# A change to a kernel

A Trainium2 kernel in raw Bass. Each change is traced through the code before it is run; then its result is given, and at the end why.

## The inputs

From the reference program:

~~~python
kernel_name = 'mk_decoder_preln_d1_seqx_r8_5eba38'
~~~

The reference program's inputs, by name, type and shape:

~~~text
x: float32 [2, 256, 512]
ctx_4096: float32 [2, 512, 512]
L0_attn_norm_w: float32 [512]
L0_attn_in_proj_w: float32 [18560, 512]
L0_attn_conv_w: float32 [10240, 4]
L0_attn_conv_b: float32 [10240]
L0_attn_dt_bias: float32 [128]
L0_attn_A_log: float32 [128]
L0_attn_Dp: float32 [128]
L0_attn_gnorm_w: float32 [8192]
L0_attn_out_proj_w: float32 [512, 8192]
L0_xattn_x1_scale: float32 [1]
L0_xattn_x1_zp: float32 [1]
L0_xattn_x2_scale: float32 [1]
L0_xattn_x2_zp: float32 [1]
L0_ffn_W: float32 [512, 512]
L0_ffn_b: float32 [512]
L0_ffn_A: float32 [512, 32]
L0_ffn_Bmat: float32 [32, 512]
L0_ffn_LiMEs: float32 [8, 32]
~~~

## The kernel

This version passes the check below. Parts that the changes do not touch are left out, as marked.

~~~python
import concourse.bass as bass
from concourse import mybir
from contextlib import ExitStack
D = 512
B, S = 2, 256
T = B * S
P = 128
TT = T // P
KT = D // P
HEADS, HD, GROUPS = 128, 64, 8
INNER = HEADS * HD
PAIRS = INNER // P
PPG = PAIRS // GROUPS
TAPS = 4
W_IN = 2 * KT * P
W_ALL = W_IN + D
N_PAR = 8
W_ROW = W_ALL + N_PAR
BC_W = 2 * KT * P
BC_ROW = BC_W + 2 * (TAPS + 1)
CTX = 512
EXPERTS, RANK = 8, 32
GATE = RANK + EXPERTS
MJ = S + P
EPS, EPS_RMS, EPS_G = 1e-5, 1e-5, 1e-5
CENTRE = 128.0
ROUND = 1.5 * 2.0 ** 23
OUT_SCALE = 16.0 / RANK
WARM_UP = 40
EARLY = 92
NEVER = -3.0e38
def late(count):
    return not isinstance(count, int) or count > 0
def build(nc, x_d, ctx_d, wdt_d, dtpar_d, normw_d, wmain_d, wbc_d, quant_d, wffn_d, ffnb_d,
          gate_d, bmat_d, limes_d, limest_d, out_d):
    f32, f32r, bf16 = mybir.dt.float32, mybir.dt.float32r, mybir.dt.bfloat16
    ALU, ACT, AX = mybir.AluOpType, mybir.ActivationFunctionType, mybir.AxisListType
    ds = bass.ds
    with ExitStack() as ctx:
        def sb(name, shape, dt=f32):
            return ctx.enter_context(nc.sbuf_tensor(name, shape, dt))
        def sem(name):
            return ctx.enter_context(nc.semaphore(name))
        cs_dram = nc.dram_tensor("cs_rows", [HEADS, T], f32).ap()
# ... lines 45 to 52 left out
        wout_hi = sb("wout_hi", [P, 4, D], f32r)
# ... lines 54 to 123 left out
        def ctxq(n):
            return ctx_raw[:, n - 1, :].bitcast(bf16)[:, 0:D] if n else ctx_first[:]
        def wffn(k, lower):
            if k < 2:
                return (wbc_lo if lower else wbc_hi)[:, k * D:(k + 1) * D]
            return (wffn_lo if lower else wffn_hi)[:, (k - 2) * D:(k - 1) * D]
        ps_out = ctx.enter_context(nc.psum_tensor("ps_out", [P, TT, D], f32))
        ps_h = ctx.enter_context(nc.psum_tensor("ps_h", [P, T], f32))
        ps_z = ctx.enter_context(nc.psum_tensor("ps_z", [P, T], f32))
        ps_y = ctx.enter_context(nc.psum_tensor("ps_y", [P, T], f32))
        ps_t = ctx.enter_context(nc.psum_tensor("ps_t", [P, T], f32))
# ... lines 135 to 143 left out
        pe_hid, pe_gate, pe_bc, pe_cb = sem("pe_hid"), sem("pe_gate"), sem("pe_bc"), sem("pe_cb")
        pe_tr, pe_y, pe_out, pe_ss = sem("pe_tr"), sem("pe_y"), sem("pe_out"), sem("pe_ss")
        act_tap, act_hid, act_gate = sem("act_tap"), sem("act_hid"), sem("act_gate")
        act_tapbc, act_bc, act_exp = sem("act_tapbc"), sem("act_bc"), sem("act_exp")
        act_yhi, act_sq = sem("act_yhi"), sem("act_sq")
        dve_conv, dve_convbc, dve_hiddt = sem("dve_conv"), sem("dve_convbc"), sem("dve_hiddt")
        low_win, low_wout, low_wbc, dve_cb = sem("low_win"), sem("low_wout"), sem("low_wbc"), sem("dve_cb")
        dve_m, dve_v, dve_yg, dve_ylo = sem("dve_m"), sem("dve_v"), sem("dve_yg"), sem("dve_ylo")
        dve_ms, dve_acc = sem("dve_ms"), sem("dve_acc")
        hi_win, pool_wout, hi_wbc = sem("hi_win"), sem("pool_wout"), sem("hi_wbc")
        pool_own, pool_sel = sem("pool_own"), sem("pool_sel")
        pool_sq, pool_rstd = sem("pool_sq"), sem("pool_rstd")
        act_ctx, dve_ctx, dve_half = sem("act_ctx"), sem("dve_ctx"), sem("dve_half")
# ... lines 157 to 166 left out
        def slots(eng, slot):
            for k in range(PPG):
                slot(eng, k, 0, k, True, False)
            with eng.Fori(1, GROUPS - 1) as g:
                for k in range(PPG):
                    slot(eng, PPG * g + k, g, k, False, False)
            for k in range(PPG):
                slot(eng, PPG * (GROUPS - 1) + k, GROUPS - 1, k, False, True)
        block = ctx.enter_context(nc.Block())
        @block.sync
        def _(eng):
# ... lines 178 to 183 left out
            for r in range(4):
                eng.dma_start(w_raw[:, r, :], wmain_d[r]).then_inc(w_in[r], 16)
            eng.dma_start(qpar[:], quant_d.rearrange("a n -> (a n)").partition_broadcast(P)).then_inc(qpar_in, 16)
            eng.dma_start(ctx_raw[:], ctx_d.rearrange("b (k p) d -> p (b k) d", p=P)).then_inc(ctx_in, 16)
            eng.wait_ge(pre_dve, DVE_CS)
            eng.dma_start(cs_dram, csT).then_inc(cs_out, 16)
            eng.wait_ge(cs_out, 16)
            def slot(eng, s, g, k, first, last):
                r = k % 4
                if not (first and k < 4):
                    if late(s - 3):
                        eng.wait_ge(dve_ylo, s - 3)
                    eng.dma_start(w_raw[:, r, :], wmain_d[s]).then_inc(w_in[r], 16)
                if first and k == 1:
                    eng.wait_ge(pre_pe, PE_TOK)
                if late(s - 1):
                    eng.wait_ge(act_exp, s - 1)
                for b in range(B):
                    eng.dma_start(csx[:, k % 2, b, :, 0:S],
                                  cs_dram[ds(2 * s, 2), b * S:(b + 1) * S].unsqueeze(0).broadcast_to([P, 2, S])
                                  ).then_inc(csx_in[k % 2], 16)
                if first and k == 4:
                    eng.dma_start(biasb[:], ffnb_d.rearrange("a n -> (a n)").partition_broadcast(P)).then_inc(ffn_in, 16)
                    eng.dma_start(gate_raw[:], gate_d).then_inc(ffn_in, 16)
                    eng.dma_start(limes[:], limes_d).then_inc(ffn_in, 16)
                    eng.dma_start(limesT[:], limest_d).then_inc(ffn_in, 16)
                if k == 1:
                    eng.wait_ge(act_bc, 2 * g + 2)
                    if last:
                        eng.dma_start(bc_raw[:, 0:BC_W], wffn_d[:, 0:2 * D]).then_inc(bc_in, 16)
                    else:
                        eng.dma_start(bc_raw[:], wbc_d[g + 1]).then_inc(bc_in, 16)
                if last and k == 6:
                    eng.wait_ge(low_wbc, GROUPS + 1)
                    eng.dma_start(bc_raw[:, 0:BC_W], wffn_d[:, 2 * D:]).then_inc(bc_in, 16)
            slots(eng, slot)
            eng.wait_ge(pe_ss, GROUPS)
            eng.dma_start(bmat, bmat_d).then_inc(bmat_in, 16)
            for t in range(TT):
# ... lines 223 to 226 left out
        def _(eng):
# ... lines 228 to 233 left out
            eng.tensor_tensor(rstd[:], ms[:], half_neg[:], ALU.pow).then_inc(pre_pool, 1)
            def split_in(r4, r2):
                eng.tensor_scalar(win_hi[:, r2, :], w_raw[:, r4, 0:W_IN], 1.0, 0.0, ALU.mult,
                                  ALU.add).then_inc(hi_win, 1)
            def split_out(r4):
                eng.tensor_scalar(wout_hi[:, r4, :], w_raw[:, r4, W_IN:W_ALL], 1.0, 0.0,
                                  ALU.mult, ALU.add).then_inc(pool_wout, 1)
            def lower_in(r4, r2, n):
                eng.wait_ge(hi_win, n)
                eng.tensor_tensor(win_lo[:, r2, :], w_raw[:, r4, 0:W_IN], win_hi[:, r2, :].bitcast(f32),
                                  ALU.subtract).then_inc(low_win, 1)
            def lower_out(r4, n):
                eng.wait_ge(pool_wout, n)
                eng.tensor_tensor(wout_lo[:, r4, :], w_raw[:, r4, W_IN:W_ALL], wout_hi[:, r4, :].bitcast(f32),
                                  ALU.subtract).then_inc(low_wout, 1)
            def lower_bc(n):
                eng.wait_ge(hi_wbc, n)
                eng.tensor_tensor(wbc_lo[:], bc_raw[:, 0:BC_W], wbc_hi[:].bitcast(f32),
                                  ALU.subtract).then_inc(low_wbc, 1)
            eng.wait_ge(w_in[0], 16)
            lower_bc(1)
            lower_in(0, 0, 1)
            split_out(0)
            lower_out(0, 1)
            for t in range(TT):
                eng.wait_ge(pre_dve, DVE_RES)
                eng.wait_ge(pre_pe, KT)
                eng.tensor_scalar(acc[:, t, :], acc[:, t, :], resid[:, 0, t:t + 1], resid[:, 1, t:t + 1], ALU.mult,
                                  ALU.add).then_inc(pre_pool, 1)
            eng.wait_ge(w_in[1], 16)
            split_in(1, 1)
            split_out(1)
            lower_in(1, 1, 2)
            lower_out(1, 2)
            def own_sums(s, r2):
                eng.tensor_copy(cs_own[:, r2], cs_tok[:, :, ds(2 * s, 2)]).then_inc(pool_own, 1)
            never = eng.to_reg(NEVER)
            def select(r2):
                blocks = csx[:, r2].rearrange("p b h m -> p (b h) m")
                for to, at in ((0, 0), (S, P)):
                    eng.affine_select(out=blocks[:, :, to:to + P], in_=blocks[:, :, at:at + P],
                                      compare_op=ALU.is_ge, fill=never, base=0, pattern=[[0, 2 * B], [1, P]],
                                      channel_multiplier=-1).then_inc(pool_sel, 1)
            eng.wait_ge(pre_act, ACT_TOK)
            own_sums(0, 0)
            eng.wait_ge(csx_in[0], 32)
            select(0)
            def slot(eng, s, g, k, first, last):
                r2, r4 = k % 2, k % 4
                n4 = (k + 1) % 4
                if first and k == 0:
                    own_sums(1, 1)
                    eng.wait_ge(csx_in[1], 32)
                    select(1)
                    return
                if k == 2 and not first:
                    eng.wait_ge(dve_ms, g)
                    eng.tensor_tensor(rstd[:], ms[:], half_neg[:], ALU.pow).then_inc(pool_rstd, 1)
                if not (last and k == PPG - 1):
                    eng.wait_ge(w_in[n4], 16 * (2 * g + (k + 1) // 4 + 1))
                    if late(s):
                        eng.wait_ge(pe_gate, s)
                    if late(s - 2):
                        eng.wait_ge(pe_out, s - 2)
                if k == 4:
                    eng.wait_ge(bc_in, 16 * (g + 2))
                    eng.wait_ge(pe_bc, 2 * g + 2)
                if not (last and k == PPG - 1):
                    if late(s):
                        eng.wait_ge(act_exp, s)
                    own_sums(s + 1, 1 - r2)
                if not (last and k == PPG - 1):
                    split_in(n4, (k + 1) % 2)
                    split_out(n4)
                    eng.wait_ge(csx_in[1 - r2], 32 * (4 * g + (k + 1) // 2 + 1))
                    lower_in(n4, (k + 1) % 2, s + 2)
                    select(1 - r2)
                    lower_out(n4, s + 2)
                if k == 4:
                    eng.tensor_scalar(wbc_hi[:], bc_raw[:, 0:BC_W], 1.0, 0.0, ALU.mult, ALU.add).then_inc(hi_wbc, 1)
                    lower_bc(g + 2)
                sum_squares(s, g, k, first)
            def sum_squares(s, g, k, first):
                n = (k - 2) % PPG
                gs = g if k >= 2 else g - 1
                if n == 0 or (first and k < 2):
                    return
                eng.wait_ge(act_sq, s - 1)
                if n == 1:
                    if late(gs):
                        eng.wait_ge(pe_ss, gs)
                    eng.tensor_tensor(sqacc[:], sq[:, 0, :], sq[:, 1, :], ALU.add).then_inc(pool_sq, 1)
                else:
                    eng.wait_ge(pool_sq, (PPG - 1) * gs + n - 1)
                    eng.tensor_tensor(sqacc[:], sqacc[:], sq[:, n % 2, :], ALU.add).then_inc(pool_sq, 1)
            slots(eng, slot)
            sum_squares(PAIRS, GROUPS, 0, False)
            eng.wait_ge(dve_ms, GROUPS)
            eng.tensor_tensor(rstd[:, 0:1], ms[:, 0:1], half_neg[:, 0:1], ALU.pow).then_inc(pool_rstd, 1)
            eng.tensor_tensor(rstd[:, 1:TT], ms[:, 1:TT], half_neg[:, 1:TT], ALU.pow).then_inc(pool_rstd, 1)
            def root(r, t):
                eng.wait_ge(ln_var, TT * r + t + 1)
                eng.tensor_tensor(lnr[:, r, t:t + 1], lnv[:, r, t:t + 1], half_neg[:, 0:1],
                                  ALU.pow).then_inc(ln_root, 1)
            def add_bias(t):
                eng.wait_ge(ffn_in, 64)
                eng.wait_ge(ln_out, t + 1)
                eng.tensor_tensor(acc[:, t, :], acc[:, t, :], biasb[:], ALU.add).then_inc(bias_add, 1)
            for r in range(2):
                for t in range(TT):
# ... lines 344 to 347 left out
        def _(eng):
# ... lines 349 to 370 left out
            def tap_bc(which, g, bank, out):
                base = BC_W + which * (TAPS + 1)
                eng.wait_ge(pe_bc, 2 * g + which + 1)
                if late(2 * g):
                    eng.wait_ge(act_bc, 2 * g + which)
                eng.activation(out, bank[:], ACT.Identity, bias=bc_raw[:, base + TAPS:base + TAPS + 1],
                               scale=bc_raw[:, base + TAPS - 1:base + TAPS]).then_inc(act_tapbc, 1)
            def silu_bc(which, g, src):
                eng.wait_ge(dve_convbc, 6 * g + 3 * which + 3)
                if late(2 * g):
                    eng.wait_ge(pe_cb, 2 * g)
                eng.activation(bcT[:, which, :], src, ACT.Silu).then_inc(act_bc, 1)
            def tap(s, g, k):
                r4 = k % 4
                eng.wait_ge(pe_hid, s + 1)
                eng.wait_ge(w_in[r4], 16 * (2 * g + k // 4 + 1))
                if late(s):
                    eng.wait_ge(act_hid, s)
                eng.activation(conv[:], ps_h[:], ACT.Identity, bias=w_raw[:, r4, W_ALL + 4:W_ALL + 5],
                               scale=w_raw[:, r4, W_ALL + 3:W_ALL + 4]).then_inc(act_tap, 1)
            eng.wait_ge(pre_dve, DVE_ONEP)
            eng.activation(logs, onep, ACT.Ln).then_inc(pre_act, 1)
# ... lines 393 to 396 left out
            def slot(eng, s, g, k, first, last):
                if k == 0 and first:
# ... lines 399 to 403 left out
                    silu_bc(1, g, gate[:, 1, :])
                    hidden(s, k)
                    gates(s, k)
                    decays(s, k)
                    return
                if first and k == 1:
                    tap(s, g, k)
                    decays(s, k)
                    scale_context(0)
                    hidden(s, k)
                    gates(s, k)
                    return
                decays(s, k, 0)
                finish_y(s, g, k, first)
                decays(s, k, 1)
                if k == PPG - 1 and not last:
                    tap_bc(0, g + 1, ps_z, conv_bc[:])
                if k == 0:
                    tap_bc(1, g, ps_z, conv_bc[:])
                tap(s, g, k)
                if first:
                    scale_context(k - 1)
                if last and k == 4:
                    scale_context(PPG - 1)
                if k == PPG - 1 and not last:
                    silu_bc(0, g + 1, conv_bc[:])
                if k == 0:
                    silu_bc(1, g, conv_bc[:])
                hidden(s, k)
                gates(s, k)
            def decays(s, k, part=None):
                r2 = k % 2
                if part != 1:
                    eng.wait_ge(pool_own, s + 1)
                    eng.wait_ge(pool_sel, 2 * s + 2)
                    if late(s - 1):
                        eng.wait_ge(pe_y, s - 1)
                for b in range(B) if part is None else (part,):
                    for h in range(2):
                        for t, lo, n in ((2 * b, 0, S), (2 * b + 1, S, P)):
                            done = eng.activation(decay[:, r2, b, h, lo:lo + n], csx[:, r2, b, h, lo:lo + n],
                                                  ACT.Exp, bias=cs_own[:, r2, t, h:h + 1])
                if part != 0:
                    done.then_inc(act_exp, 1)
            def hidden(s, k):
                eng.wait_ge(dve_conv, 3 * s + 3)
                if late(s - 1):
                    eng.wait_ge(dve_v, s - 1)
                eng.activation(hidT[:, k % 2, :], conv[:], ACT.Silu).then_inc(act_hid, 1)
            def gates(s, k):
                eng.wait_ge(pe_gate, s + 1)
                if late(s - 1):
                    eng.wait_ge(dve_yg, s - 1)
                eng.activation(gate[:, k % 2, :], ps_z[:], ACT.Silu).then_inc(act_gate, 1)
            def scale_context(k):
                if k == 0:
                    eng.wait_ge(ctx_in, 16)
                    eng.wait_ge(dve_half, 11)
                eng.activation(ctx_raw[:, k, :], ctx_raw[:, k, :], ACT.Identity, bias=qpar[:, 3:4],
                               scale=qinv[:, 1:2]).then_inc(act_ctx, 1)
            def finish_y(s, g, k, first):
                q2, q4 = k % 2, (k - 2) % 4
                eng.wait_ge(dve_yg, s - 1)
                if late(s - 3):
                    eng.wait_ge(pe_out, s - 3)
                eng.activation(y_hi[:, q2, :], yg[:, q2, :], ACT.Copy,
                               scale=w_raw[:, q4, W_ALL + 6:W_ALL + 7]).then_inc(act_yhi, 1)
                if not (first and k < 4):
                    gs, ks = (g, k - 4) if k >= 4 else (g - 1, k - 4 + PPG)
                    eng.wait_ge(pool_sq, (PPG - 1) * gs + max(ks, 1))
                eng.activation(sq[:, q2, :], yg[:, q2, :], ACT.Square).then_inc(act_sq, 1)
            slots(eng, slot)
            eng.wait_ge(bc_in, 16 * (GROUPS + 2))
            eng.activation(wffn_hi[:], bc_raw[:, 0:BC_W], ACT.Copy).then_inc(ffn_split, 1)
            eng.wait_ge(ffn_in, 64)
            eng.activation(gate_hi[:], gate_raw[:], ACT.Copy).then_inc(gate_split, 1)
            finish_y(PAIRS, GROUPS, 0, False)
            finish_y(PAIRS + 1, GROUPS, 1, False)
            def column_sums(b):
                eng.wait_ge(c_mm, b + 1)
                eng.wait_ge(act_exp, PAIRS)
                eng.activation(ctxsum[0:1, b, :], work[2 + b][0:1, :], ACT.Identity, bias=qcon[0:1, 3:4],
                               scale=qcon[0:1, 0:1]).then_inc(c_sum, 1)
            def scaled(t):
                eng.wait_ge(q_shift, t + 1)
                eng.wait_ge(act_exp, PAIRS)
                eng.activation(qscaled[:, t, :], acc[:, t, :], ACT.Relu, bias=shiftq[:, t:t + 1],
                               scale=lnr[:, 0, t:t + 1]).then_inc(q_scaled, 1)
            def centred(t):
                eng.wait_ge(q_whole, t + 1)
                eng.wait_ge(dve_yg, PAIRS)
                eng.activation(qround[:, t, :], qscaled[:, t, :], ACT.Identity, bias=unround[:]).then_inc(q_round, 1)
            def q_turned(t):
                eng.wait_ge(q_tr, t + 1)
                eng.wait_ge(dve_v, PAIRS)
                eng.activation(qT[:, t, :], ps_out[:, t, :].bitcast(bf16)[:, 0:D], ACT.Copy).then_inc(q_copy, 1)
            def row_sums(t):
                eng.wait_ge(x_mm, t + 1)
                eng.activation(rowsum[:, t:t + 1], ps_out[:, t, D // 2:D // 2 + 1], ACT.Copy,
                               scale=qcon[:, 5:6]).then_inc(r_sum, 1)
            def n_upper(t):
                eng.wait_ge(n_tr, t + 1)
                eng.activation(xT_hi[:, t, :], ps_out[:, t, :], ACT.Copy).then_inc(n_hi, 1)
            def gate_copy(t):
                eng.wait_ge(g_mm, t + 1)
                eng.activation(zh[:, t * P:(t + 1) * P], ps_out[0:GATE, t, 0:P], ACT.Copy).then_inc(g_copy, 1)
# ... lines 510 to 535 left out
            eng.wait_ge(bmat_in, 16)
            eng.wait_ge(dve_ylo, PAIRS)
            eng.wait_ge(out_tile, TT)
            eng.activation(bst[0:RANK, :], bmat, ACT.Copy).then_inc(bst_done, 1)
# ... lines 540 to 550 left out
        def _(eng):
            n_pre = [0]
            def pre(ins):
                n_pre[0] += 1
                ins.then_inc(pre_dve, 1)
# ... lines 556 to 578 left out
            eng.wait_ge(pre_pool, POOL_RSTD)
            pre(eng.tensor_scalar(resid[:, 0, :], rstd[:], 1.0, None, ALU.add))
            pre(eng.scalar_tensor_tensor(out=resid[:, 1, :], in0=mv[:, :, 0], scalar=-1.0, in1=rstd[:],
                                         op0=ALU.mult, op1=ALU.mult))
# ... lines 583 to 590 left out
            eng.wait_ge(pre_act, ACT_SIZE + 1)
            pre(eng.tensor_scalar(onep, expo, 1.0, None, ALU.add))
            assert n_pre[0] == DVE_ONEP
            eng.wait_ge(pre_dve, n_pre[0])
            pre(eng.scalar_tensor_tensor(out=rest, in0=onep, scalar=-1.0, in1=expo, op0=ALU.add, op1=ALU.subtract))
            def convolve(out, src, w, done, count):
                src_b = src.rearrange("p (b t) -> p b t", b=B)
                out_b = out.rearrange("p (b t) -> p b t", b=B)
                for n, back in enumerate((1, 2, 3)):
                    if n:
                        eng.wait_ge(done, count + n)
                    eng.scalar_tensor_tensor(out=out_b[:, :, back:], in0=src_b[:, :, 0:S - back],
                                             scalar=w[:, TAPS - 1 - back:TAPS - back], in1=out_b[:, :, back:],
                                             op0=ALU.mult, op1=ALU.add).then_inc(done, 1)
            def conv_group(which, g, bank, out):
                base = BC_W + which * (TAPS + 1)
                eng.wait_ge(act_tapbc, 2 * g + which + 1)
                convolve(out, bank[:], bc_raw[:, base:base + TAPS], dve_convbc, 6 * g + 3 * which)
# ... lines 609 to 615 left out
            pre(eng.tensor_scalar(expo, dtT, negA[:], -1.0, ALU.mult, ALU.mult))
            eng.wait_ge(pre_dve, n_pre[0])
            for b in range(B):
                pre(eng.tensor_tensor_scan(csT[:, b * S:(b + 1) * S], onesT[:, b * S:(b + 1) * S],
                                           expo[:, b * S:(b + 1) * S], 0.0, ALU.mult, ALU.add))
            assert n_pre[0] == DVE_CS
            conv_group(0, 0, ps_z, conv_bc[:])
            def slot(eng, s, g, k, first, last):
                if not (first and k < 2):
                    combine(s, k)
                if not (first and k == 0):
                    scale_hidden(s, k)
                if k == 2 and not first:
                    add_group(g - 1)
                if not (first and k == 0):
                    mask(s, g, k)
                if not (first and k < 2):
                    lower_y(s, k)
                if k == PPG - 1 and not last:
                    conv_group(0, g + 1, ps_z, conv_bc[:])
                if k == 0 and not first:
                    conv_group(1, g, ps_z, conv_bc[:])
                conv_hidden(s, k)
                if k == 0 and first:
                    conv_group(1, g, ps_y, gate[:, 1, :])
                if k == 0:
                    if late(s):
                        eng.wait_ge(dve_m, s)
                    eng.wait_ge(pe_cb, 2 * g + 1)
                    eng.tensor_copy(cbm[:, 1, :], ps_h[:, 0:MJ]).then_inc(dve_cb, 1)
                    eng.wait_ge(pe_cb, 2 * g + 2)
                    eng.tensor_copy(cbm[:, 0, :], ps_t[:, 0:MJ]).then_inc(dve_cb, 1)
                if k == 1 and not first:
                    mean_squares(g - 1)
                if first and k == 0:
                    constants()
                if first and k >= 2:
                    quantise_context(k - 2)
                if first and k == PPG - 1:
                    eng.wait_ge(pre_pool, POOL_RSTD + TT)
                if last and k in (4, 5):
                    quantise_context(k + 2)
            def mask(s, g, k):
                eng.wait_ge(act_exp, s)
                if k == 1:
                    eng.wait_ge(dve_cb, 2 * g + 2)
                q2 = (k - 1) % 2
                eng.tensor_tensor(decay[:, q2], decay[:, q2], cbm[:].unsqueeze(2).broadcast_to([P, B, 2, MJ]),
                                  ALU.mult).then_inc(dve_m, 1)
            def conv_hidden(s, k):
                eng.wait_ge(act_tap, s + 1)
                convolve(conv[:], ps_h[:], w_raw[:, k % 4, W_ALL:W_ALL + TAPS], dve_conv, 3 * s)
            def constants():
                eng.tensor_copy(identb[:], ident[:]).then_inc(dve_half, 1)
                eng.wait_ge(qpar_in, 16)
                for n in range(2):
                    eng.reciprocal(qinv[:, n:n + 1], qpar[:, 2 * n:2 * n + 1]).then_inc(dve_half, 1)
                    eng.tensor_scalar(qcon[:, n:n + 1], qpar[:, 2 * n + 1:2 * n + 2], -1.0, CENTRE, ALU.mult,
                                      ALU.add).then_inc(dve_half, 1)
                eng.tensor_tensor(qcon[:, 2:3], qpar[:, 0:1], qpar[:, 2:3], ALU.mult).then_inc(dve_half, 1)
                eng.tensor_tensor(qcon[:, 4:5], qpar[:, 0:1], qpar[:, 0:1], ALU.mult).then_inc(dve_half, 1)
                eng.memset(unround[:], -(ROUND + CENTRE)).then_inc(dve_half, 1)
                eng.memset(onesf[:], 1.0).then_inc(dve_half, 1)
                eng.wait_ge(dve_half, 9)
                eng.tensor_scalar(qcon[:, 3:4], qcon[:, 0:1], qcon[:, 1:2], float(CTX), ALU.mult,
                                  ALU.mult).then_inc(dve_half, 1)
                eng.tensor_tensor(qcon[:, 5:6], qcon[:, 1:2], qcon[:, 2:3], ALU.mult).then_inc(dve_half, 1)
            def quantise_context(k):
                x = ctx_raw[:, k, :]
                eng.wait_ge(act_ctx, k + 1)
                eng.tensor_scalar(x, x, 0.0, 255.0, ALU.max, ALU.min).then_inc(dve_ctx, 1)
                eng.wait_ge(dve_ctx, 2 * k + 1)
                eng.tensor_scalar(ctxq(k), x, ROUND, -(ROUND + CENTRE), ALU.add, ALU.add).then_inc(dve_ctx, 1)
            def scale_hidden(s, k):
                q2 = (k - 1) % 2
                eng.wait_ge(pe_tr, s)
                if late(s - 2):
                    eng.wait_ge(pe_y, s - 2)
                own = dt_tok[:, :, ds(2 * (s - 1), 2)].unsqueeze(3).broadcast_to([P, TT, 2, HD])
                eng.tensor_tensor(hid_dt[:, q2].rearrange("p t (h c) -> p t h c", h=2),
                                  ps_t[:].rearrange("p (t h c) -> p t h c", t=TT, h=2), own,
                                  ALU.mult).then_inc(dve_hiddt, 1)
            def combine(s, k):
                q2, q4 = k % 2, (k - 2) % 4
                eng.wait_ge(pe_y, s - 1)
                eng.wait_ge(act_hid, s - 1)
                if late(s - 2):
                    eng.wait_ge(dve_yg, s - 2)
                eng.scalar_tensor_tensor(out=v[:], in0=hidT[:, q2, :], scalar=w_raw[:, q4, W_ALL + 5:W_ALL + 6],
                                         in1=ps_y[:], op0=ALU.mult, op1=ALU.add).then_inc(dve_v, 1)
                eng.wait_ge(act_gate, s - 1)
                if late(s - 3):
                    eng.wait_ge(dve_ylo, s - 3)
                eng.wait_ge(dve_v, s - 1)
                eng.tensor_tensor(yg[:, q2, :], v[:], gate[:, q2, :], ALU.mult).then_inc(dve_yg, 1)
            def lower_y(s, k):
                q2, q4 = k % 2, (k - 2) % 4
                eng.wait_ge(act_yhi, s - 1)
                eng.scalar_tensor_tensor(out=y_lo[:, q2, :], in0=yg[:, q2, :],
                                         scalar=w_raw[:, q4, W_ALL + 6:W_ALL + 7],
                                         in1=y_hi[:, q2, :].bitcast(f32), op0=ALU.mult,
                                         op1=ALU.subtract).then_inc(dve_ylo, 1)
            def mean_squares(g):
                eng.wait_ge(pe_ss, g + 1)
                eng.tensor_scalar(ms[:], ps_t[:, 0:TT], 1.0 / (INNER // GROUPS), EPS_G, ALU.mult,
                                  ALU.add).then_inc(dve_ms, 1)
            def add_group(g):
                eng.wait_ge(pool_rstd, g + 1)
                eng.wait_ge(pe_out, PPG * (g + 1))
                for t in range(TT):
                    add_tile(t)
            def add_tile(t):
                eng.scalar_tensor_tensor(out=acc[:, t, :], in0=ps_out[:, t, :], scalar=rstd[:, t:t + 1],
                                         in1=acc[:, t, :], op0=ALU.mult, op1=ALU.add).then_inc(dve_acc, 1)
# ... lines 730 to 737 left out
            eng.tensor_tensor(wffn_lo[:], bc_raw[:, 0:BC_W], wffn_hi[:].bitcast(f32), ALU.subtract).then_inc(ffn_low, 1)
            eng.wait_ge(pe_ss, GROUPS)
            eng.tensor_reduce(ms[:], ps_h[:, 0:2 * TT].rearrange("p (n t) -> p t n", t=TT), AX.X, ALU.add).then_inc(dve_half, 1)
            eng.wait_ge(dve_half, 12)
            eng.tensor_scalar(ms[:], ms[:], 1.0 / (INNER // GROUPS), EPS_G, ALU.mult, ALU.add).then_inc(dve_ms, 1)
            eng.wait_ge(gate_split, 1)
            eng.tensor_tensor(gate_lo[:], gate_raw[:], gate_hi[:].bitcast(f32), ALU.subtract).then_inc(gate_low, 1)
            def last_group(t):
                eng.wait_ge(out_tile, t + 1)
                eng.wait_ge(pool_rstd, GROUPS + min(t, 1))
                add_tile(t)
                eng.wait_ge(dve_acc, TT * (GROUPS - 1) + t + 1)
            def moments(r, t):
                eng.bn_stats(stats[:, t, :], acc[:, t, :]).then_inc(ln_step, 1)
            def spread(r, t):
                eng.wait_ge(ln_step, 2 * (TT * r + t) + 1)
                eng.bn_aggr(mv[:, t, :], stats[:, t, :]).then_inc(ln_step, 1)
                eng.wait_ge(ln_step, 2 * (TT * r + t) + 2)
                eng.tensor_scalar(lnv[:, r, t:t + 1], mv[:, t, 1:2], EPS, None if r else qcon[:, 4:5], ALU.add,
                                  *(() if r else (ALU.mult,))).then_inc(ln_var, 1)
            def offset(t):
                eng.wait_ge(ln_root, t + 1)
                eng.scalar_tensor_tensor(out=shiftq[:, t:t + 1], in0=mv[:, t, 0:1], scalar=lnr[:, 0, t:t + 1],
                                         in1=qpar[:, 1:2], op0=ALU.mult, op1=ALU.subtract,
                                         reverse1=True).then_inc(q_shift, 1)
            def whole(t):
                eng.wait_ge(q_scaled, t + 1)
                eng.tensor_scalar(qscaled[:, t, :], qscaled[:, t, :], 255.0, ROUND, ALU.min, ALU.add).then_inc(q_whole, 1)
            def cross(t):
                eng.wait_ge(x_mm, t + 1)
                eng.scalar_tensor_tensor(out=acc[:, t, :], in0=work[t][:], scalar=qcon[:, 2:3],
                                         in1=acc[:, t, :], op0=ALU.mult, op1=ALU.add).then_inc(x_add, 1)
                eng.wait_ge(x_add, t + 1)
                moments(1, t)
                spread(1, t)
            def norm(t):
                eng.wait_ge(ln_root, TT + t + 1)
                eng.tensor_scalar(normed[:, t, :], acc[:, t, :], mv[:, t, 0:1], lnr[:, 1, t:t + 1],
                                  ALU.subtract, ALU.mult).then_inc(ln_out, 1)
            def n_lower(t):
                eng.wait_ge(n_hi, t + 1)
                eng.tensor_tensor(xT_lo[:, t, :], ps_out[:, t, :], xT_hi[:, t, :].bitcast(f32),
                                  ALU.subtract).then_inc(n_lo, 1)
# ... lines 781 to 813 left out
            def mix(ins):
                n_mix[0] += 1
                ins.then_inc(mix_dve, 1)
            def settle():
                eng.wait_ge(mix_dve, n_mix[0])
# ... lines 819 to 887 left out
        def _(eng):
            mm = nc.tensor.matmul
            def tr(out, src, n=P):
                return nc.tensor.transpose(out, src, ident[:n, :n])
            def keep_up(bank, n):
                for _ in range(n):
                    mm(bank[:, 0:P], identb[:], identb[:], start=True, stop=True)
# ... lines 895 to 898 left out
            for t in range(TT):
                if t % 2:
                    eng.wait_ge(pre_act, 1 + t // 2 + 1)
                else:
                    eng.wait_ge(pre_dve, DVE_H - 1 + t // 2)
                for k in range(KT):
# ... lines 905 to 907 left out
            def project(out, w_hi, w_lo, done):
                n = 0
                for w, h in ((w_hi, hT_hi), (w_hi, hT_lo), (w_lo, hT_hi)):
                    for k in range(KT):
                        last = mm(out, w[:, k * P:(k + 1) * P], h[:, k, :], start=n == 0, stop=n == 3 * KT - 1)
                        n += 1
                last.then_inc(done, 1)
            eng.wait_ge(pre_dve, DVE_NMR)
            for k in range(KT):
                eng.wait_ge(pre_act, ACT_HT + k + 1)
                mm(ps_t[:], wdt_hi[:, k * P:(k + 1) * P], hT_hi[:, k, :], start=k == 0, stop=False)
                mm(ps_t[:], wdt_lo[:, k * P:(k + 1) * P], hT_hi[:, k, :], start=False, stop=False)
            for k in range(KT):
                eng.wait_ge(pre_dve, DVE_RES + k + 1)
                last = mm(ps_t[:], wdt_hi[:, k * P:(k + 1) * P], hT_lo[:, k, :], start=False, stop=k == KT - 1)
            last.then_inc(pre_pe, 1)
            eng.wait_ge(low_wbc, 1)
            project(ps_z[:], wbc_hi[:, 0:KT * P], wbc_lo[:, 0:KT * P], pe_bc)
            def start_up():
                project(ps_y[:], wbc_hi[:, KT * P:], wbc_lo[:, KT * P:], pe_bc)
                eng.wait_ge(pre_dve, DVE_CS)
                for n, src in enumerate((dtT, csT)):
                    for t in range(TT):
                        last = tr(ps_out[:, n, t * P:(t + 1) * P], src[:, t * P:(t + 1) * P])
                    last.then_inc(pre_pe, 1)
            def slot(eng, s, g, k, first, last):
                r2 = k % 2
                turned = k == 0 or k == PPG - 1 and not last
                eng.wait_ge(low_win, s + 1)
                if late(3 * s):
                    eng.wait_ge(dve_conv, 3 * s)
                if k == 1:
                    eng.wait_ge(dve_cb, 2 * g + 1)
                project(ps_h[:], win_hi[:, r2, 0:KT * P], win_lo[:, r2, 0:KT * P], pe_hid)
                if first and k == 0:
                    start_up()
                if turned and not (first and k == 0):
                    project_out(s, g, k)
                if late(s):
                    eng.wait_ge(act_gate, s)
                if k == 0:
                    eng.wait_ge(dve_convbc, 3 if first else 6 * g + 6)
                if k == PPG - 1 and not last:
                    eng.wait_ge(dve_convbc, 6 * (g + 1) + 3)
                project(ps_z[:], win_hi[:, r2, KT * P:], win_lo[:, r2, KT * P:], pe_gate)
                if not turned and not (first and k < 2):
                    project_out(s, g, k)
                if k == 0:
                    products_of_bc(s, g)
                if k == 1 and not first:
                    sum_channels(s, g - 1)
                if not (first and k == 0):
                    scan_heads(s, k)
                eng.wait_ge(act_hid, s + 1)
                if k == 0:
                    eng.wait_ge(dve_cb, 2 * g + 2)
                if k == 1 and not first:
                    eng.wait_ge(dve_ms, g)
                for t in range(TT):
                    done = tr(ps_t[:, t * P:(t + 1) * P], hidT[:, r2, t * P:(t + 1) * P])
                done.then_inc(pe_tr, 1)
                if k >= PPG - 2 and not last:
                    which = k - (PPG - 2)
                    eng.wait_ge(low_wbc, g + 2)
                    eng.wait_ge(act_gate, s + 1)
                    project(ps_z[:], wbc_hi[:, which * KT * P:(which + 1) * KT * P],
                            wbc_lo[:, which * KT * P:(which + 1) * KT * P], pe_bc)
            def products_of_bc(s, g):
                eng.wait_ge(act_bc, 2 * g + 2)
                eng.wait_ge(dve_conv, 3 * s + 3)
                if late(s):
                    eng.wait_ge(dve_hiddt, s)
                for b, bank in ((1, ps_h), (0, ps_t)):
                    q = b * S
                    mm(bank[:, 0:S], bcT[:, 0, q:q + P], bcT[:, 1, q:q + S], start=True, stop=True)
                    mm(bank[:, S:MJ], bcT[:, 0, q + P:q + S], bcT[:, 1, q + P:q + S], start=True,
                       stop=True).then_inc(pe_cb, 1)
            def scan_heads(s, k):
                q2 = (k - 1) % 2
                eng.wait_ge(dve_hiddt, s)
                eng.wait_ge(dve_m, s)
                if late(s - 1):
                    eng.wait_ge(dve_v, s - 1)
                for b in range(B):
                    for src, lo, n in ((2 * b, 0, S), (2 * b + 1, S, P)):
                        for h in range(2):
                            done = mm(ps_y[h * HD:(h + 1) * HD, (b + 1) * S - n:(b + 1) * S],
                                      hid_dt[:, q2, src, h * HD:(h + 1) * HD], decay[:, q2, b, h, lo:lo + n],
                                      start=lo == 0, stop=lo > 0)
                done.then_inc(pe_y, 1)
            def project_out(s, g, k):
                pair, q2, q4 = (k - 2) % PPG, (k - 2) % 2, (k - 2) % 4
                eng.wait_ge(dve_ylo, s - 1)
                for t in range(TT):
                    if k == 2 and late(TT * g):
                        eng.wait_ge(dve_acc, TT * (g - 1) + t + 1)
                    for n, (y, w) in enumerate(((y_hi, wout_hi), (y_hi, wout_lo), (y_lo, wout_hi))):
                        done = mm(ps_out[:, t, :], y[:, q2, t * P:(t + 1) * P], w[:, q4, :],
                                  start=pair == 0 and n == 0, stop=pair == PPG - 1 and n == 2)
                done.then_inc(pe_out, 1)
            def sum_channels(s, g):
                eng.wait_ge(pool_sq, (PPG - 1) * (g + 1))
                eng.wait_ge(dve_hiddt, s)
                for t in range(TT):
                    done = mm(ps_t[:, t:t + 1], sqacc[:, t * P:(t + 1) * P], ones[:], start=True, stop=True)
                done.then_inc(pe_ss, 1)
            slots(eng, slot)
            scan_heads(PAIRS, 0)
            project_out(PAIRS, GROUPS, 0)
            eng.wait_ge(pool_sq, (PPG - 1) * GROUPS - 1)
            eng.wait_ge(dve_conv, 3 * PAIRS)
            for t in range(TT):
                mm(ps_h[:, t:t + 1], sqacc[:, t * P:(t + 1) * P], ones[:], start=True, stop=True)
            eng.wait_ge(act_sq, PAIRS)
            for t in range(TT):
                done = mm(ps_h[:, TT + t:TT + t + 1], sq[:, (PAIRS - 1) % 2, t * P:(t + 1) * P], ones[:],
                          start=True, stop=True)
            done.then_inc(pe_ss, 1)
            eng.wait_ge(low_wout, PAIRS)
            eng.wait_ge(dve_ylo, PAIRS)
            last2, last4 = (PAIRS - 1) % 2, (PAIRS - 1) % 4
            for t in range(TT):
                mm(ps_out[:, t, :], y_hi[:, last2, t * P:(t + 1) * P], wout_hi[:, last4, :], start=False, stop=False)
                mm(ps_out[:, t, :], y_hi[:, last2, t * P:(t + 1) * P], wout_lo[:, last4, :], start=False, stop=False)
                mm(ps_out[:, t, :], y_lo[:, last2, t * P:(t + 1) * P], wout_hi[:, last4, :], start=False,
                   stop=True).then_inc(out_tile, 1)
            eng.wait_ge(dve_ctx, 2 * PPG)
            eng.wait_ge(dve_v, PAIRS)
            eng.wait_ge(dve_hiddt, PAIRS)
            for b in range(B):
                for k in range(KT):
                    done = mm(work[2 + b][:], onesb[:], ctxq(b * KT + k), start=k == 0, stop=k == KT - 1)
                done.then_inc(c_mm, 1)
            def products(out, lower, upper, t, passes=(0, 1, 2)):
                for n in passes:
                    x, part = ((xT_hi, upper), (xT_hi, lower), (xT_lo, upper))[n]
                    for k in range(KT):
                        mm(out, x[:, t, k * P:(k + 1) * P], part(k), start=n == 0 and k == 0,
                           stop=n == 2 and k == KT - 1)
            def turn_rounded(t):
                eng.wait_ge(q_round, t + 1)
                eng.wait_ge(dve_acc, TT * (GROUPS - 1) + t + 1)
                bank = ps_out[:, t, :].bitcast(bf16)
                for k in range(KT):
                    done = nc.tensor.transpose(bank[:, k * P:(k + 1) * P], qround[:, t, k * P:(k + 1) * P], identb[:])
                done.then_inc(q_tr, 1)
            def cross(t):
                mm(work[t][:], onesf[0:1, :], ctxsum[0:1, t // 2, :], start=True, stop=False)
                eng.wait_ge(q_copy, t + 1)
                for k in range(KT):
                    turned = qT[:, t, k * P:(k + 1) * P]
                    mm(work[t][:], turned, ctxq(t // 2 * KT + k), start=False, stop=k == KT - 1)
                    done = mm(ps_out[:, t, D // 2:D // 2 + 1], turned, onesb[:, 0:1], start=k == 0, stop=k == KT - 1)
                done.then_inc(x_mm, 1)
            def turn_normed(t):
                eng.wait_ge(ln_out, t + 1)
                eng.wait_ge(r_sum, t + 1)
                for k in range(KT):
                    done = tr(ps_out[:, t, k * P:(k + 1) * P], normed[:, t, k * P:(k + 1) * P])
                done.then_inc(n_tr, 1)
            def gate_columns(t):
                eng.wait_ge(n_lo, t + 1)
                eng.wait_ge(gate_low, 1)
                n = 0
                for w, x in ((gate_hi, xT_hi), (gate_hi, xT_lo), (gate_lo, xT_hi)):
                    for k in range(KT):
                        done = mm(ps_out[0:GATE, t, 0:P], w[:, k, :], x[:, t, k * P:(k + 1) * P], start=n == 0,
                                  stop=n == 3 * KT - 1)
                        n += 1
                done.then_inc(g_mm, 1)
            def ffn(t, passes=(0, 1, 2)):
                eng.wait_ge(x_add, t + 1)
                eng.wait_ge(ffn_low, 1)
                eng.wait_ge(low_wbc, GROUPS + 1)
                products(work[t][:], lambda k: wffn(k, True), lambda k: wffn(k, False), t, passes)
            spare = work[3]
# ... lines 1084 to 1137 left out
DVE_VAR = 4 + 2 * TT + 2
DVE_NMR = DVE_VAR + 2
DVE_H = DVE_NMR + TT // 2
DVE_RES = DVE_H + 2
DVE_HT = DVE_RES + KT
DVE_ONEP = DVE_HT + 2
DVE_CS = DVE_ONEP + 4 + B
ACT_HT = 1 + TT // 2
ACT_SIZE = ACT_HT + KT + 2
ACT_TOK = ACT_SIZE + 4
POOL_LNR = 3
POOL_RSTD = POOL_LNR + 1
PE_DT = KT + 1
PE_TOK = PE_DT + 2
MIX_ABS = 3
MIX_SCALES = MIX_ABS + 4
MIX_LOGITS = MIX_SCALES + 3
MIX_THRESH = MIX_LOGITS + 3 + B + 1
MIX_WT = MIX_THRESH + 7
MIX_ZP = MIX_WT + 1
# ... lines 1158 to 1160 left out
    def by_width(w):
        return w.T.reshape(KT, P, -1).transpose(1, 0, 2)
# ... lines 1163 to 1201 left out
def kernel(**inputs):
# ... lines 1203 to 1208 left out
    for name, a in lay_out(inputs).items():
        a = np.ascontiguousarray(a)
        arrays[f"in_{name}"] = a
        args.append(nc.dram_tensor(f"in_{name}", a.shape, mb.dt.from_np(a.dtype), kind="ExternalInput").ap())
    args.append(nc.dram_tensor("out_x", (B, S, D), mb.dt.float32, kind="ExternalOutput").ap())
# ... lines 1214 to 1217 left out
~~~

## The check

Each version is built for the chip and then run in the instruction-level simulator with its race detector on. The run must end, and the outputs must be finite and agree with the reference within bounds. A version can fail by a data race, a semaphore race, a deadlock, NaN or inf, wrong values, a read of memory that it has not written, or a refusal by the build. The simulator fills memory that was never written with NaN and refuses most reads of bytes that still belong to an earlier tile.

## Change 1, to the kernel above

~~~diff
--- before.py
+++ after.py
@@ -193,6 +193,7 @@
                 if not (first and k < 4):
                     if late(s - 3):
                         eng.wait_ge(dve_ylo, s - 3)
+                        eng.wait_ge(low_wout, s - 3)
                     eng.dma_start(w_raw[:, r, :], wmain_d[s]).then_inc(w_in[r], 16)
                 if first and k == 1:
                     eng.wait_ge(pre_pe, PE_TOK)
@@ -262,9 +263,7 @@
                                   ALU.add).then_inc(pre_pool, 1)
             eng.wait_ge(w_in[1], 16)
             split_in(1, 1)
-            split_out(1)
             lower_in(1, 1, 2)
-            lower_out(1, 2)
             def own_sums(s, r2):
                 eng.tensor_copy(cs_own[:, r2], cs_tok[:, :, ds(2 * s, 2)]).then_inc(pool_own, 1)
             never = eng.to_reg(NEVER)
@@ -286,15 +285,15 @@
                     eng.wait_ge(csx_in[1], 32)
                     select(1)
                     return
-                if k == 2 and not first:
+                if k == 3 and not first:
                     eng.wait_ge(dve_ms, g)
                     eng.tensor_tensor(rstd[:], ms[:], half_neg[:], ALU.pow).then_inc(pool_rstd, 1)
                 if not (last and k == PPG - 1):
                     eng.wait_ge(w_in[n4], 16 * (2 * g + (k + 1) // 4 + 1))
                     if late(s):
                         eng.wait_ge(pe_gate, s)
-                    if late(s - 2):
-                        eng.wait_ge(pe_out, s - 2)
+                if late(s - 3):
+                    eng.wait_ge(pe_out, s - 3)
                 if k == 4:
                     eng.wait_ge(bc_in, 16 * (g + 2))
                     eng.wait_ge(pe_bc, 2 * g + 2)
@@ -302,23 +301,23 @@
                     if late(s):
                         eng.wait_ge(act_exp, s)
                     own_sums(s + 1, 1 - r2)
+                sum_squares(s, g, k, first)
                 if not (last and k == PPG - 1):
                     split_in(n4, (k + 1) % 2)
-                    split_out(n4)
                     eng.wait_ge(csx_in[1 - r2], 32 * (4 * g + (k + 1) // 2 + 1))
                     lower_in(n4, (k + 1) % 2, s + 2)
                     select(1 - r2)
-                    lower_out(n4, s + 2)
+                split_out(r4)
+                lower_out(r4, s + 1)
                 if k == 4:
                     eng.tensor_scalar(wbc_hi[:], bc_raw[:, 0:BC_W], 1.0, 0.0, ALU.mult, ALU.add).then_inc(hi_wbc, 1)
                     lower_bc(g + 2)
-                sum_squares(s, g, k, first)
             def sum_squares(s, g, k, first):
-                n = (k - 2) % PPG
-                gs = g if k >= 2 else g - 1
-                if n == 0 or (first and k < 2):
+                n = (k - 3) % PPG
+                gs = g if k >= 3 else g - 1
+                if n == 0 or (first and k < 3):
                     return
-                eng.wait_ge(act_sq, s - 1)
+                eng.wait_ge(act_sq, s - 2)
                 if n == 1:
                     if late(gs):
                         eng.wait_ge(pe_ss, gs)
@@ -328,6 +327,7 @@
                     eng.tensor_tensor(sqacc[:], sqacc[:], sq[:, n % 2, :], ALU.add).then_inc(pool_sq, 1)
             slots(eng, slot)
             sum_squares(PAIRS, GROUPS, 0, False)
+            sum_squares(PAIRS + 1, GROUPS, 1, False)
             eng.wait_ge(dve_ms, GROUPS)
             eng.tensor_tensor(rstd[:, 0:1], ms[:, 0:1], half_neg[:, 0:1], ALU.pow).then_inc(pool_rstd, 1)
             eng.tensor_tensor(rstd[:, 1:TT], ms[:, 1:TT], half_neg[:, 1:TT], ALU.pow).then_inc(pool_rstd, 1)
@@ -413,14 +413,13 @@
                     hidden(s, k)
                     gates(s, k)
                     return
-                decays(s, k, 0)
-                finish_y(s, g, k, first)
-                decays(s, k, 1)
+                decays(s, k)
                 if k == PPG - 1 and not last:
                     tap_bc(0, g + 1, ps_z, conv_bc[:])
                 if k == 0:
                     tap_bc(1, g, ps_z, conv_bc[:])
                 tap(s, g, k)
+                finish_y(s, g, k, first)
                 if first:
                     scale_context(k - 1)
                 if last and k == 4:
@@ -431,20 +430,18 @@
                     silu_bc(1, g, conv_bc[:])
                 hidden(s, k)
                 gates(s, k)
-            def decays(s, k, part=None):
+            def decays(s, k):
                 r2 = k % 2
-                if part != 1:
-                    eng.wait_ge(pool_own, s + 1)
-                    eng.wait_ge(pool_sel, 2 * s + 2)
-                    if late(s - 1):
-                        eng.wait_ge(pe_y, s - 1)
-                for b in range(B) if part is None else (part,):
+                eng.wait_ge(pool_own, s + 1)
+                eng.wait_ge(pool_sel, 2 * s + 2)
+                if late(s - 1):
+                    eng.wait_ge(pe_y, s - 1)
+                for b in range(B):
                     for h in range(2):
                         for t, lo, n in ((2 * b, 0, S), (2 * b + 1, S, P)):
                             done = eng.activation(decay[:, r2, b, h, lo:lo + n], csx[:, r2, b, h, lo:lo + n],
                                                   ACT.Exp, bias=cs_own[:, r2, t, h:h + 1])
-                if part != 0:
-                    done.then_inc(act_exp, 1)
+                done.then_inc(act_exp, 1)
             def hidden(s, k):
                 eng.wait_ge(dve_conv, 3 * s + 3)
                 if late(s - 1):
@@ -625,17 +622,17 @@
                     combine(s, k)
                 if not (first and k == 0):
                     scale_hidden(s, k)
-                if k == 2 and not first:
+                if k == 3 and not first:
                     add_group(g - 1)
                 if not (first and k == 0):
                     mask(s, g, k)
-                if not (first and k < 2):
-                    lower_y(s, k)
                 if k == PPG - 1 and not last:
                     conv_group(0, g + 1, ps_z, conv_bc[:])
                 if k == 0 and not first:
                     conv_group(1, g, ps_z, conv_bc[:])
                 conv_hidden(s, k)
+                if not (first and k < 2):
+                    lower_y(s, k)
                 if k == 0 and first:
                     conv_group(1, g, ps_y, gate[:, 1, :])
                 if k == 0:
@@ -645,7 +642,7 @@
                     eng.tensor_copy(cbm[:, 1, :], ps_h[:, 0:MJ]).then_inc(dve_cb, 1)
                     eng.wait_ge(pe_cb, 2 * g + 2)
                     eng.tensor_copy(cbm[:, 0, :], ps_t[:, 0:MJ]).then_inc(dve_cb, 1)
-                if k == 1 and not first:
+                if k == 2 and not first:
                     mean_squares(g - 1)
                 if first and k == 0:
                     constants()
@@ -950,18 +947,18 @@
                 if k == PPG - 1 and not last:
                     eng.wait_ge(dve_convbc, 6 * (g + 1) + 3)
                 project(ps_z[:], win_hi[:, r2, KT * P:], win_lo[:, r2, KT * P:], pe_gate)
-                if not turned and not (first and k < 2):
+                if not turned and not (first and k < 3):
                     project_out(s, g, k)
                 if k == 0:
                     products_of_bc(s, g)
-                if k == 1 and not first:
+                if k == 2 and not first:
                     sum_channels(s, g - 1)
                 if not (first and k == 0):
                     scan_heads(s, k)
                 eng.wait_ge(act_hid, s + 1)
                 if k == 0:
                     eng.wait_ge(dve_cb, 2 * g + 2)
-                if k == 1 and not first:
+                if k == 2 and not first:
                     eng.wait_ge(dve_ms, g)
                 for t in range(TT):
                     done = tr(ps_t[:, t * P:(t + 1) * P], hidT[:, r2, t * P:(t + 1) * P])
@@ -996,10 +993,10 @@
                                       start=lo == 0, stop=lo > 0)
                 done.then_inc(pe_y, 1)
             def project_out(s, g, k):
-                pair, q2, q4 = (k - 2) % PPG, (k - 2) % 2, (k - 2) % 4
-                eng.wait_ge(dve_ylo, s - 1)
+                pair, q2, q4 = (k - 3) % PPG, (k - 3) % 2, (k - 3) % 4
+                eng.wait_ge(dve_ylo, s - 2)
                 for t in range(TT):
-                    if k == 2 and late(TT * g):
+                    if k == 3 and late(TT * g):
                         eng.wait_ge(dve_acc, TT * (g - 1) + t + 1)
                     for n, (y, w) in enumerate(((y_hi, wout_hi), (y_hi, wout_lo), (y_lo, wout_hi))):
                         done = mm(ps_out[:, t, :], y[:, q2, t * P:(t + 1) * P], w[:, q4, :],
@@ -1012,8 +1009,10 @@
                     done = mm(ps_t[:, t:t + 1], sqacc[:, t * P:(t + 1) * P], ones[:], start=True, stop=True)
                 done.then_inc(pe_ss, 1)
             slots(eng, slot)
+            project_out(PAIRS, GROUPS, 0)
             scan_heads(PAIRS, 0)
-            project_out(PAIRS, GROUPS, 0)
+            eng.wait_ge(low_wout, PAIRS - 1)
+            project_out(PAIRS + 1, GROUPS, 1)
             eng.wait_ge(pool_sq, (PPG - 1) * GROUPS - 1)
             eng.wait_ge(dve_conv, 3 * PAIRS)
             for t in range(TT):
~~~

### Trace

1. The diff, in order.
- Sync: adds `wait_ge(low_wout, s - 3)` before the `w_raw[:, r]` load.
- Pool preamble: drops `split_out(1)` and `lower_out(1, 2)`.
- Pool slot: `rstd` moves from k=2 to k=3. The `pe_out` wait becomes s-3 and leaves the `if`. `sum_squares` moves ahead of `split_in`. `split_out`/`lower_out` now take the slot's own pair (`r4`, s+1).
- `sum_squares`: index k-3, `act_sq` threshold s-2, one more tail call.
- ACT: `decays` is unsplit; `finish_y` follows `tap`.
- DVE: `add_group` at k=3, `lower_y` after `conv_hidden`, `mean_squares` at k=2.
- PE: `project_out` takes pair s-3, `sum_channels` and the `dve_ms` wait move to k=2, and the tail has two `project_out` calls.

2. Does every pair still get its `wout` halves? The preamble makes pair 0 (`pool_wout`=1, `low_wout`=1). Pool slot 0 returns early. Slot 1 does `split_out(1)`, `lower_out(1, 2)`, and slot s leaves both counters at s+1. Slot 127 lies outside the `not last` branch and reaches 128. Pool waits for pair s's `w_in` in slot s-1, or in the preamble for pair 1. The numbering is whole, and PE's final `wait_ge(low_wout, PAIRS)` is reachable.

3. Can `split_out(r4)` overwrite `wout_hi` while PE reads it? Slot s replaces pair s-4. PE's first `project_out` is slot 3 (pair 0), so `pe_out` equals s-2 after slot s and pair p done means p+1. Pair s-4 needs s-3, exactly the wait: slot 4 waits 1, slot 64 waits 61, slot 127 waits 124. PE reaches s-3 in its slot s-1. Closed.

4. Are `wout_hi`/`wout_lo` ready when PE uses pair s-3? `project_out` waits `dve_ylo` and, at k=3, `dve_acc`. PE slot s has earlier waited `low_win` ≥ s+1, posted by Pool slot s-1, while `lower_out` of pair s-3 is Pool slot s-3. The Trainium skill calls the GpSimd queue strict FIFO but warns that its cores are not joined between instructions; a semaphore increment, however, fires only when all eight have finished, and each core works its share in order. So `low_win` at s+1 covers earlier Pool work. In the tail, pair 125 is covered by `low_win`=128 from Pool slot 126, and pair 126 by the new `low_wout` ≥ 127. Pair 127 has its own wait.

5. Can Sync overwrite `w_raw[r]` before its readers finish? The load of pair s replaces s-4. `split_out`/`lower_out` of s-4 end at `low_wout` = s-3, the added wait. `lower_y` of s-4 gives `dve_ylo` = s-3, after `finish_y` and `combine` of that pair. Pair 4 waits 1 and 1. Pool posts it in slot s-4, so no cycle arises.

6. Indices of `project_out`. Slot 3: pair 0, q2=0, q4=0, `dve_ylo` ≥ 1. Slot 64 (k=0): pair index 5, q2=1, q4=1; the true pair is 61, and 61%8=5, 61%4=1. Slot 128: pair 125, q4=1, q2=1. Slot 129: pair 126, index 6, q4=2, q2=0. The last block uses q2=1, q4=3 and stops the group. `start` falls on index 0 at k=3, where the `dve_acc` wait also sits. Correct.

7. Are `y_hi`/`y_lo` safe with PE a slot later? `finish_y(s)` writes over pair s-4 and waits `pe_out` ≥ s-3, still the right count. `lower_y` waits `act_yhi`, which follows that wait. For s=129 it needs 126, given by `project_out(PAIRS)`, now issued first in the tail; that call needs `dve_ylo` 126 from DVE slot 127. No cycle.

8. `sq` rotation: `finish_y(s)` overwrites pair s-4. For k=5, `pool_sq` ≥ 7g+1 comes from Pool slot k=4. For k=4, ks=0 and max(ks,1)=1, so ACT slot 8g+4 needs Pool slot 8g+4's n=1 sum. Could that lock? Before that sum Pool waits `pe_gate` s, `pe_out` s-3, `bc_in`, `pe_bc`, `act_exp` s, `act_sq` s-2 and `pe_ss` g, all from slot s-1 or earlier, and `w_in` of pair s+1, whose load waits `dve_ylo` s-2 from DVE slot s-1. The sum now precedes the `csx_in` wait too. Closed. For k=3, ks=7 asks 7g in total, reached by n=7 in Pool slot 8g+2. Tail: slot 127 gives 53, `sum_squares(PAIRS)` 54, `sum_squares(PAIRS + 1)` 55. `finish_y(128)` asks 53, `finish_y(129)` asks 54, PE asks 55. The n=6 sum waits `act_sq` 127 and reads `sq[0]`, pair 126.

9. Group end. PE slot 8g+2 `sum_channels` asks `pool_sq` 7g from Pool slot 8g+2, placed before `split_in`. It also waits `dve_hiddt` ≥ s, so DVE has read `ps_t`. DVE slot 8g+2 `mean_squares` reads `ps_t`, and PE's transposes wait `dve_ms` g. Before `mean_squares`, DVE needs `act_tap` s+1 and `act_yhi` s-1; ACT's slot needs `pe_hid` s+1, already posted, and `pool_sq` from Pool slot 8g+1. No cycle. Slot 8g+1 no longer has the `sum_channels` wait, but `scan_heads` there waits `dve_hiddt` ≥ s before the transposes.

10. Slot 8g+3: Pool makes `rstd` after `dve_ms` g. DVE `add_group` waits `pool_rstd` g and `pe_out` 8g, reached after PE slot 8g+2. PE's k=3 `project_out` waits `dve_acc` before each bank's start. DVE waits nothing from PE's slot 8g+3 before that. `sqacc` is rewritten at k=4 after `pe_ss` ≥ g. The banks do not collide.

11. `yg` reuse: `combine(s)` overwrites pair s-4, read by the Square in `finish_y(s-2)`. It waits `act_gate` ≥ s-1, from `gates(s-2)`, which still follows `finish_y(s-2)` in the ACT slot. `dve_ylo` s-3 covers `lower_y`. Closed.

12. In `tap`/`conv_hidden` the moves put `finish_y` and `lower_y` later within a slot. PE slot s asks only `dve_ylo` s-2, from DVE slot s-1, so turned slots k=0 and k=7 also progress. At k=0 `lower_y` precedes the `cbm` copies, and its ACT producer does not wait on them.

13. The DVE tail and the buffer declarations are left out, so an alias there cannot be judged. The printed lines show one consistent one-slot delay. The riskiest access is the rewrite of `w_raw[r]` against the delayed `split_out`, closed by `eng.wait_ge(low_wout, s - 3)`. The tightest wait is k=4 `finish_y`, closed in step 8, since ahead of the sum Pool waits for nothing of ACT's slot 8g+4. The forecast is a pass.

Verdict before the run: it passes the check (chance of passing: 88 in 100).

### Result

The version passed the check. It also gave the right result on a Trainium2 chip.

## Why change 1 passed

A near version failed with a data race:

~~~text
RaceCondition: Single-core race (core 0)
READ(wout_hi) without proper synchronization with prior op WRITE(wout_hi) which is Pool instruction #533, but this READ is only synchronized with Pool instructions through #532.
Prior Instruction I-927 :  PL TensorScalarPtr out=[dt.float32r@wout_hi_set+1024:[[2048, 128], [1, 512]]] in=[dt.float32@w_raw_set+4112:[[6176, 128], [1, 512]], 1, 0] op0=AluOpType.mult reverse0=False op1=AluOpType.add reverse1=False apply_transpose=False is_tensor_scalar_addr=False is_scalar_tensor_tensor=False is_tensor_tensor_scan=False negate_second_output=False  update:S[pool_wout]++1
[cut]
~~~

From that version to this one:

~~~diff
--- before.py
+++ after.py
@@ -1012,4 +1012,5 @@
             project_out(PAIRS, GROUPS, 0)
             scan_heads(PAIRS, 0)
+            eng.wait_ge(low_wout, PAIRS - 1)
             project_out(PAIRS + 1, GROUPS, 1)
             eng.wait_ge(pool_sq, (PPG - 1) * GROUPS - 1)
~~~

The weakest place is PE's last `project_out(PAIRS + 1, GROUPS, 1)`. PAIRS is 8192/128 = 64, so it projects pair 62 and reads `wout_hi` slot 2. Pool now makes that half at the end of its slot 62, by `split_out(r4)` and `lower_out(r4, s + 1)`, after `lower_in` and `select`.

In the slots PE is covered: `wait_ge(low_win, s + 1)` is met in Pool slot s-1, after pair s-3's `lower_out` in the same queue. The last such wait, `low_win` at 64, is met in Pool slot 62 before that slot's `split_out`. `dve_ylo` at 63 does not help: `finish_y(PAIRS, ...)` writes `y_hi` before its `pool_sq` wait. Only `eng.wait_ge(low_wout, PAIRS - 1)`, value 63, orders the read.

The near version lacks just that line. Its message names Pool's write of `wout_hi_set+1024`, with row 2048: 1024/512 = slot 2 = 62 % 4. PE was synchronized only through #532, one short of #533; #532 is likely the second `affine_select`, reached through `pool_sel`, `act_exp` and `dve_m`. The reader is likely this `project_out`, as the message prints no reader. The deciding rule, that a read needs proper synchronization with the prior write, comes from the message; the placement comes from the code.

The trace in hindsight. Step 4 decided it: it found that the tail needs "the new `low_wout`" besides `low_win`. Its values are wrong, since there are 64 pairs, not 128.
- Step 2, "reaches 128": slot 63 reaches 64.
- Step 3, "slot 127 waits 124": slot 63 waits 60; "slot 64 waits 61": Pool has no slot 64.
- Step 4, "`low_wout` ≥ 127": 63, for pair 62; pair 125 is 61, and "`low_win`=128 from Pool slot 126" is 64 from slot 62.
- Step 6, "Slot 128: pair 125": slot 64, pair 61; "Slot 129: pair 126": slot 65, pair 62.
- Step 7, "For s=129 it needs 126": s=65 needs 62; "`dve_ylo` 126 from DVE slot 127": 62, from slot 63.
- Step 8, "slot 127 gives 53": slot 63; "`finish_y(128)`" and "`finish_y(129)`": s=64 and s=65, with the thresholds 53 and 54 right; "`act_sq` 127" and "pair 126": 63, pair 62.

The pass settles step 13's doubt about left-out aliases for the simulator's check; the chip result was right too.

To carry over. When a producer's work is moved later within its queue, check at the peeled tail whether the semaphore that covered it in the loop is still posted after it; otherwise add a wait that covers it, such as one on the producer's own semaphore.
